# A change to a kernel

A Trainium2 kernel in raw Bass. Each change is traced through the code before it is run; then its result is given, and at the end why.

## The inputs

From the reference program:

~~~python
kernel_name = 'mk_sandwich_d1_jaxref_r8_5b6e8d'
~~~

The reference program's inputs, by name, type and shape:

~~~text
L0_attn_x: float32 [1, 2048, 128]
L0_attn_W_DQ: float32 [128, 32]
L0_attn_W_UQ: float32 [32, 128]
L0_attn_W_QR: float32 [32, 64]
L0_attn_W_DKV: float32 [128, 32]
L0_attn_W_UK: float32 [32, 128]
L0_attn_W_UV: float32 [32, 128]
L0_attn_W_KR: float32 [128, 4]
L0_attn_W_O: float32 [128, 128]
L0_ffn_w1_w: float32 [512, 128]
L0_ffn_w1_s: float32 [512]
L0_ffn_w2_w: float32 [512, 128]
L0_ffn_w2_s: float32 [512]
L0_ffn_h1_w: float32 [512, 512]
L0_ffn_h1_s: float32 [512]
L0_ffn_h2_w: float32 [512, 512]
L0_ffn_h2_s: float32 [512]
L0_ffn_w3_w: float32 [128, 512]
L0_ffn_w3_s: float32 [128]
~~~

## The kernel

This version passes the check below.

~~~python
from contextlib import ExitStack
import numpy as np
import concourse.bass as bass
from concourse import mybir
F32 = mybir.dt.float32
F32R = mybir.dt.float32r
BF16 = mybir.dt.bfloat16
ALU = mybir.AluOpType
ACT = mybir.ActivationFunctionType
S = 2048
D = 128
H, DH, DR = 16, 8, 4
DQK = DH + DR
LAT = 32
HID = 512
MB = HID // 128
TILE = 512
NT = S // TILE
NB = TILE // 128
KB = S // 128
NQ = H // 4
PARTS = 3
ROWS = PARTS * PARTS * DQK
VW = DH + 1
EPS = 1e-5
SCALE = 1.0 / float(np.sqrt(np.float32(DQK)))
HI = float(np.exp(80.0 * SCALE))
LO = float(np.exp(-80.0 * SCALE))
PBUF = 4
SLOTS = 3
def steps():
    out = []
    for t in range(NT):
        blocks = []
        for d in range(NB):
            blocks += [NB * t + d] + [t * d + n for n in range(t)] if DIAG_FIRST else [t * d + n for n in range(t)] + [NB * t + d]
        out += [(t, i, kb, max(0, kb - NB * t) * 128) for i, kb in enumerate(blocks)]
    return out
DIAG_FIRST = True
STEPS = steps()
NSTEP = len(STEPS)
KEYS_USED = [1 + max(s for s, (t, _, kb, _) in enumerate(STEPS) if t == NT - 1 and kb // NB == c) for c in range(NT)]
LAST = [NB * (t + 1) * (t + 2) // 2 for t in range(NT)]
EDGE = 7
EVACUATE, TURN, NORMALISE = 1, 3, 3
LAG = 2
SLOT = [h % SLOTS for h in range(2 * NSTEP)]
SLOT_USED = [max(u for u in range(h - 2 * NSTEP, h) if SLOT[u % (2 * NSTEP)] == SLOT[h]) + 1 for h in range(2 * NSTEP)]
LO_STEPS = (28, 30, 32)
LO_PIECES = len(LO_STEPS) * (NQ - 1)
LO_COLS = -(-(3 + 2 * MB) * HID // (LO_PIECES * 128)) * 128
LNB = 4
LN2_ORDER = [("att", 0), ("ffn", 0), ("att", 1), ("att", 2), ("ffn", 1), ("att", 3), ("ffn", 2), ("ffn", 3)]
LN2_NTH = {what: NT + n for n, what in enumerate(LN2_ORDER)}
LN2_SLOT = {what: (NT + n) % LNB for n, what in enumerate(LN2_ORDER)}
FFN_PLAN = [("h1", 1, 0), ("h1", 2, 0), ("h1", 3, 0), ("gate", 0, 1), ("up", 0, 1), ("gate", 1, 1), ("up", 1, 1), ("h2", 0, 0),
            ("gate", 2, 1), ("up", 2, 1), ("h2", 1, 0), ("gate", 3, 1), ("up", 3, 1), ("h2", 2, 0), ("h2", 3, 0),
            ("h1", 0, 1), ("down", 0, 0)]
FF_BANKS = 6
def ffn_counts():
    signals = {"mm": ("gate", "up", "h1", "h2", "down"), "act": ("gate", "h1", "h2", "down"), "dve": ("gate", "up"),
               "low": ("h1", "h2"), "u": ("up",)}
    at, total = {}, {}
    for kind, tiles in (("first", (1,)), ("mid", (0, 1)), ("last", (0,))):
        for name, stages in signals.items():
            n = 0
            for pos, (stage, m, tile) in enumerate(FFN_PLAN):
                if tile in tiles:
                    n += stage in stages
                    at[kind, name, pos] = n
            total[kind, name] = n
    return at, total
AT, TOTAL = ffn_counts()
def build(nc, x, wdown, wup, table, ident, mask, wo, w12, h12, w3, scales, out):
    with ExitStack() as ctx:
        def sb(name, shape, dt=F32, stack=ctx):
            return stack.enter_context(nc.sbuf_tensor(name, shape, dt))
        def sem(name):
            return ctx.enter_context(nc.semaphore(name))
        x_sb = sb("x_sb", [128, KB, D])
        attn = sb("attn", [128, KB, D])
        id_sb = sb("id_sb", [128, 128])
        wo_sb = sb("wo_sb", [128, D])
        sc_sb = sb("sc_sb", [128, 4 * MB + 1])
        w12h = sb("w12h", [128, 2, HID], F32R)
        h12h = sb("h12h", [128, 2, MB, HID], F32R)
        w3h = sb("w3h", [128, MB, D], F32R)
        w_lo = sb("w_lo", [128, LO_PIECES * LO_COLS], F32R)
        w12l = w_lo[:, 0:2 * HID].rearrange("p (g m) -> p g m", g=2)
        w3l = w_lo[:, 2 * HID:3 * HID].rearrange("p (k m) -> p k m", k=MB)
        h12l = w_lo[:, 3 * HID:11 * HID].rearrange("p (g k m) -> p g k m", g=2, k=MB)
        stat = sb("stat", [128, LNB, NB, 6])
        mv = sb("mv", [128, LNB, NB, 2])
        var_eps = sb("var_eps", [128, LNB, NB])
        rstd = sb("rstd", [128, LNB, NB])
        neg_half = sb("neg_half", [128, NB])
        lo_max = sb("lo_max", [128, LO_PIECES])
        lo_any = sb("lo_any", [128, 1])
        ones_col = sb("ones_col", [128, 1])
        lo_flag = sb("lo_flag", [1, 1])
        half_sc = sb("half_sc", [128, 2, MB])
        split = ExitStack()
        parts = [[sb(f"part{n}{b}", [128, PARTS, TILE], BF16, stack=split) for b in range(2)] for n in range(3)]
        resid = [[sb(f"resid{n}{b}", [128, TILE], stack=split) for b in range(2)] for n in range(3)]
        rope = [sb(f"rope{i}", [128, TILE], stack=split) for i in range(3)]
        split.close()
        x1 = sb("x1", [128, KB, D])
        yb = sb("yb", [128, 2, NB, D])
        attnT = sb("attnT", [128, TILE])
        xn2 = sb("xn2", [128, 2, NB, D])
        xTh = sb("xTh", [128, S], F32R)
        xTl = sb("xTl", [128, S], F32R)
        y_sb = sb("y_sb", [128, TILE])
        acc_sb = sb("acc_sb", [128, TILE])
        rcp = sb("rcp", [128, NB, 4])
        o_y = sb("o_y", [128, NB, D])
        att = ExitStack()
        w_raw = sb("w_raw", [128, 2 * MB * HID], stack=att)
        v_all = sb("v_all", [128, KB, NQ, 4 * VW], stack=att)
        v_quad = sb("v_quad", [128, KB, 4, VW], stack=att)
        k_st = sb("k_st", [ROWS, NT, 4 * TILE], BF16, stack=att)
        q_st = sb("q_st", [ROWS, NT, 4 * TILE], BF16, stack=att)
        msk = sb("msk", [128, 128], stack=att)
        zeros = sb("zeros", [128, NB * 4 * VW], stack=att)
        up_sb = sb("up_sb", [128, 512], F32R, stack=att)
        lo_rows = sb("lo_rows", [128, 1], stack=att)
        proj = ExitStack()
        wd_sb = sb("wd_sb", [128, 3 * 128], stack=proj)
        up_raw = sb("up_raw", [128, 512], stack=proj)
        xn = sb("xn", [128, KB, D], stack=proj)
        xnT = sb("xnT", [128, 2, TILE], stack=proj)
        tab = sb("tab", [128, NT, 2, TILE], stack=proj)
        up_hi = sb("up_hi", [128, 512], F32R, stack=proj)
        c_sb = [sb(f"c{i}_sb", [128, TILE], F32R, stack=proj) for i in range(2)]
        proj.close()
        p_sb = sb("p_sb", [128, PBUF, 4, TILE], stack=att)
        att.close()
        ffn = ExitStack()
        g_h = [sb(f"g{i}h", [128, MB, TILE], F32R, stack=ffn) for i in range(3)]
        g_l = [sb(f"g{i}l", [128, MB, TILE], F32R, stack=ffn) for i in range(3)]
        g_f = [sb(f"gf{i}", [128, TILE], stack=ffn) for i in range(4)]
        t_f = [sb(f"tf{i}", [128, TILE], stack=ffn) for i in range(2)]
        r_f = [sb(f"rf{i}", [128, TILE], stack=ffn) for i in range(2)]
        u_f = [sb(f"uf{i}", [128, TILE], stack=ffn) for i in range(2)]
        ffn.close()
        ps = ctx.enter_context(nc.psum_tensor("ps", [128, 8, TILE], F32))
        B_TR, B_C, B_RA, B_RB, B_QC, B_KC, B_V = 0, 1, 3, 4, 5, 6, 7
        B_ACC = 6
        B_MID = [7, 6, 6, 7]
        B_FLAG, B_XT, B_YT = 6, 6, 7
        qk_dram = [nc.dram_tensor(f"qk_parts{t}", [2, NQ, PARTS, DQK, 4, TILE], BF16).ap() for t in range(NT)]
        x_in = [sem(f"x_in{t}") for t in range(NT)]
        tab_in = [sem(f"tab_in{t}") for t in range(NT)]
        id_in = sem("id_in")
        wd_in = sem("wd_in")
        up_in = sem("up_in")
        late_in = sem("late_in")
        ffnw_in = [sem(f"ffnw_in{i}") for i in range(2)]
        up_split = sem("up_split")
        lo_rows_set = sem("lo_rows_set")
        ffnw_split = sem("ffnw_split")
        filled = sem("filled")
        stats_done = sem("stats_done")
        stats_seen = sem("stats_seen")
        mv_done = sem("mv_done")
        var_ready = sem("var_ready")
        rstd_ready = sem("rstd_ready")
        scales_ready = sem("scales_ready")
        xn_ready = sem("xn_ready")
        tr_done = sem("tr_done")
        xnT_ready = sem("xnT_ready")
        down_done = sem("down_done")
        c_hi = sem("c_hi")
        c_lo = sem("c_lo")
        up_done = sem("up_done")
        v_copied = sem("v_copied")
        rope_mul = sem("rope_mul")
        rope_done = sem("rope_done")
        part0 = [sem(f"part0_{n}") for n in range(3)]
        resid0 = [sem(f"resid0_{n}") for n in range(3)]
        part1 = [sem(f"part1_{n}") for n in range(3)]
        part2 = [sem(f"part2_{n}") for n in range(3)]
        parts_out = [sem(f"parts_out{t}") for t in range(NT)]
        k_in = [sem(f"k_in{t}") for t in range(NT)]
        q_in = [sem(f"q_in{t}") for t in range(NT)]
        v_in = sem("v_in")
        scores_done = sem("scores_done")
        exp_done = sem("exp_done")
        clip_done = sem("clip_done")
        pv_done = sem("pv_done")
        acc_zero = sem("acc_zero")
        acc_out = sem("acc_out")
        accT_done = sem("accT_done")
        rcp_done = sem("rcp_done")
        attn_done = sem("attn_done")
        lo_step = sem("lo_step")
        flag_mm = sem("flag_mm")
        flag_ready = sem("flag_ready")
        at_done = sem("at_done")
        attnT_ready = sem("attnT_ready")
        wo_done = sem("wo_done")
        y_copied = sem("y_copied")
        ln_sub = sem("ln_sub")
        ln_mul = sem("ln_mul")
        x1_ready = sem("x1_ready")
        xn2_sub = sem("xn2_sub")
        xn2_ready = sem("xn2_ready")
        t2_done = sem("t2_done")
        xTh_ready = sem("xTh_ready")
        xTl_ready = sem("xTl_ready")
        ff_mm = sem("ff_mm")
        ff_act = sem("ff_act")
        ff_dve = sem("ff_dve")
        g_low = sem("g_low")
        u_low = sem("u_low")
        uh_ready = sem("uh_ready")
        yT_done = sem("yT_done")
        o_ready = sem("o_ready")
        oy_copied = sem("oy_copied")
        o_out = sem("o_out")
        block = ctx.enter_context(nc.Block())
        DOWNS, UPS = 4, 5
        OUTS = 3 * PARTS
        FILLS = 6
        def run(extra, key):
            for what, *args in extra.get(key, []):
                what(*args)
        def run_between(extra, t, stage, m):
            if isinstance(t, int):
                run(extra, (t, stage, m))
        def ffn_tiles(eng, segment):
            segment(-1, "first", None)
            segment(0, "mid", "first")
            with eng.Fori(1, NT - 1) as t:
                segment(t, "mid", "mid")
            segment(NT - 1, "last", "mid")
        def products(kind):
            return [(pos, stage, m) for pos, (stage, m, _) in enumerate(FFN_PLAN) if (kind, "mm", pos) in AT]
        def base(name, t):
            return 0 if isinstance(t, int) and t < 0 else t * TOTAL["mid", name] + TOTAL["first", name]
        def done(name, t, kind, prev, pos, before=False):
            if not before:
                return base(name, t) + AT[kind, name, pos] if (kind, name, pos) in AT else None
            if prev is None or (prev, name, pos) not in AT:
                return None
            return base(name, t) - (TOTAL[prev, name] - AT[prev, name, pos])
        def gelu_buffer(pos):
            return [p for p, (stage, _, _) in enumerate(FFN_PLAN) if stage in ("h1", "h2")].index(pos) % len(g_f)
        def earlier(stages, pos, step, n_all):
            order = [p for p, (stage, _, _) in enumerate(FFN_PLAN) if stage in stages]
            i = order.index(pos) - step
            return order[i % n_all], i < 0
        def wait(eng, semaphore, value):
            if not isinstance(value, int) or value > 0:
                eng.wait_ge(semaphore, value)
        def quads(eng, step, tail):
            for s in range(EDGE):
                step(0, s)
            with eng.Fori(0, NQ - 1) as q:
                for s in range(EDGE, NSTEP):
                    step(q, s)
                for s in range(EDGE):
                    step(q + 1, s)
            for s in range(EDGE, NSTEP):
                step(NQ - 1, s)
            tail()
        @block.sync
        def _(sp):
            x_t = x.rearrange("o (t n p) d -> t p (o n) d", t=NT, p=128)
            def load_x(t):
                sp.dma_start(x_sb[:, NB * t:NB * (t + 1), :], x_t[t]).then_inc(x_in[t], 16)
            def load_table(t):
                sp.dma_start(tab[:, t, :, :], table[:, :, t * TILE:(t + 1) * TILE].rearrange("g p n -> p g n")).then_inc(tab_in[t], 16)
            load_x(0)
            sp.dma_start(id_sb[:], ident).then_inc(id_in, 16)
            sp.dma_start(wd_sb[:], wdown).then_inc(wd_in, 16)
            sp.dma_start(up_raw[:], wup).then_inc(up_in, 16)
            load_x(1)
            load_table(0)
            load_x(2)
            load_x(3)
            for t in range(1, NT):
                load_table(t)
            sp.dma_start(msk[:], mask).then_inc(late_in, 16)
            sp.dma_start(wo_sb[:], wo).then_inc(late_in, 16)
            sp.dma_start(sc_sb[:], scales).then_inc(late_in, 16)
            def load_q(quad, t):
                src = qk_dram[t][0, bass.ds(quad, 1)].rearrange("o i d h n -> (o i d) (h n)")
                sp.dma_start(q_st[:, t, :], src.unsqueeze(1).to_broadcast([PARTS * DQK, PARTS, 4 * TILE])).then_inc(q_in[t], 16)
            def load_k(quad, t):
                for i in range(PARTS):
                    src = qk_dram[t][1, bass.ds(quad, 1)].rearrange("o j d h n -> (o d) j (h n)")
                    sp.dma_start(k_st[i * PARTS * DQK:(i + 1) * PARTS * DQK, t, :], src).then_inc(k_in[t], 16)
            def load_first(t):
                sp.wait_ge(parts_out[t], 16 * OUTS)
                load_k(0, t)
                load_q(0, t)
            def store_part(t, n, i):
                sp.wait_ge((part0, part1, part2)[i][n], t + 1)
                if n < 2:
                    dst = qk_dram[t][n, :, i, 0:DH]
                else:
                    dst = qk_dram[t][:, :, i, DH:DQK].rearrange("x q d h n -> (x q) d h n")
                sp.dma_start(dst.rearrange("q d h n -> q (d h) n"), parts[n][t % 2][:, i, :]).then_inc(parts_out[t], 16)
            for t in range(NT):
                for n, i in ((0, 0), (1, 0), (0, 1), (1, 1), (2, 0), (0, 2), (1, 2), (2, 1), (2, 2)):
                    store_part(t, n, i)
                if t > 0:
                    load_first(t - 1)
            load_first(NT - 1)
            sp.dma_start(w_raw[:, 0:2 * HID].rearrange("p (g m) -> p g m", g=2), w12.rearrange("g p m -> p g m")).then_inc(ffnw_in[0], 16)
            sp.dma_start(w_raw[:, 2 * HID:2 * HID + MB * D].rearrange("p (k m) -> p k m", k=MB),
                         w3.rearrange("(k p) m -> p k m", p=128)).then_inc(ffnw_in[0], 16)
            sp.wait_ge(ffnw_split, 4)
            sp.dma_start(w_raw[:, :].rearrange("p (g k m) -> p g k m", g=2, k=MB),
                         h12.rearrange("g (k p) m -> p g k m", p=128)).then_inc(ffnw_in[1], 16)
            with sp.Fori(0, NQ - 1) as q:
                for t in range(NT - 1):
                    sp.wait_ge(scores_done, q * (2 * NSTEP) + 2 * LAST[t])
                    load_q(q + 1, t)
                for c in range(NT):
                    sp.wait_ge(scores_done, q * (2 * NSTEP) + 2 * KEYS_USED[c])
                    load_k(q + 1, c)
                load_q(q + 1, NT - 1)
            out_t = out.rearrange("o (n p) d -> p (o n) d", p=128)
            def store(t):
                sp.dma_start(out_t[:, bass.ds(t * NB, NB), :], x1[:, bass.ds(t * NB, NB), :]).then_inc(o_out, 16)
            with sp.Fori(0, NT - 1) as t:
                sp.wait_ge(o_ready, t + 2)
                store(t)
            sp.wait_ge(o_ready, NT + 1)
            store(NT - 1)
            sp.wait_ge(o_out, 16 * NT)
        @block.gpsimd
        def _(pool):
            pool.memset(neg_half[:], -0.5).then_inc(filled, 1)
            pool.memset(v_all[:], 1.0).then_inc(filled, 1)
            pool.memset(zeros[:], 0.0).then_inc(filled, 1)
            pool.memset(ones_col[:], 1.0).then_inc(filled, 1)
            pool.memset(w_lo[:, 11 * HID:].bitcast(F32), 0.0).then_inc(filled, 1)
            pool.wait_ge(filled, 5)
            def inverse_root(nth, slot):
                pool.wait_ge(var_ready, nth + 1)
                pool.tensor_tensor(rstd[:, slot, :], var_eps[:, slot, :], neg_half[:], ALU.pow).then_inc(rstd_ready, 1)
            def last_part(n, t):
                pool.wait_ge(part1[n], t + 1)
                pool.tensor_tensor(parts[n][t % 2][:, 2, :], resid[n][t % 2][:], parts[n][t % 2][:, 1, :],
                                   ALU.subtract).then_inc(part2[n], 1)
            inverse_root(0, 0)
            inverse_root(1, 1)
            pool.wait_ge(up_split, 1)
            pool.tensor_tensor(up_sb[:], up_raw[:], up_hi[:].bitcast(F32), ALU.subtract).then_inc(up_split, 1)
            inverse_root(2, 2)
            inverse_root(3, 3)
            for t in range(NT):
                pool.wait_ge(rope_mul, t + 1)
                wait(pool, resid0[2], t)
                pool.tensor_tensor(rope[2][:], rope[0][:], rope[1][:], ALU.add).then_inc(rope_done, 1)
                for n in range(3):
                    last_part(n, t)
            def v_stage(quad, c):
                return pool.tensor_tensor(v_quad[:, NB * c:NB * (c + 1), :, :].rearrange("p k h v -> p k (h v)"),
                                          v_all[:, NB * c:NB * (c + 1), bass.ds(quad, 1), :].rearrange("p k o v -> p k (o v)"),
                                          zeros[:].rearrange("p (k v) -> p k v", k=NB), ALU.add)
            pool.wait_ge(v_copied, NT)
            for c in range(NT):
                v_stage(0, c).then_inc(v_in, 1)
            raw12 = w_raw[:, 0:2 * HID].rearrange("p (g m) -> p g m", g=2)
            raw3 = w_raw[:, 2 * HID:2 * HID + MB * D].rearrange("p (k m) -> p k m", k=MB)
            rawh = w_raw[:, :].rearrange("p (g k m) -> p g k m", g=2, k=MB)
            pool.wait_ge(ffnw_in[0], 32)
            def hi(dst, src):
                flat = zeros[:, 0:1]
                for _ in range(len(src.shape) - 2):
                    flat = flat.unsqueeze(1)
                pool.tensor_tensor(dst, src, flat.to_broadcast(src.shape), ALU.add).then_inc(ffnw_split, 1)
            hi(w12h[:], raw12)
            hi(w3h[:], raw3)
            pool.wait_ge(ffnw_split, 2)
            pool.tensor_tensor(w12l, raw12, w12h[:].bitcast(F32), ALU.subtract).then_inc(ffnw_split, 1)
            pool.tensor_tensor(w3l, raw3, w3h[:].bitcast(F32), ALU.subtract).then_inc(ffnw_split, 1)
            pool.wait_ge(ffnw_in[1], 16)
            hi(h12h[:], rawh)
            pool.wait_ge(ffnw_split, 5)
            pool.tensor_tensor(h12l, rawh, h12h[:].bitcast(F32), ALU.subtract).then_inc(ffnw_split, 1)
            with pool.Fori(0, NQ - 1) as q:
                for c in range(NT):
                    pool.wait_ge(pv_done, q * NSTEP + KEYS_USED[c])
                    v_stage(q + 1, c).then_inc(v_in, 1)
            def normalised_add(dst, res, src, y, slot, nth, ready):
                pool.tensor_tensor(y, src, mv[:, slot, :, 0:1].to_broadcast([128, NB, D]), ALU.subtract).then_inc(ln_sub, 1)
                pool.wait_ge(ln_sub, nth + 1)
                pool.tensor_tensor(y, y, rstd[:, slot, :].unsqueeze(2).to_broadcast([128, NB, D]), ALU.mult).then_inc(ln_mul, 1)
                pool.wait_ge(ln_mul, nth + 1)
                pool.tensor_tensor(dst, res, y, ALU.add).then_inc(ready, 1)
            def root(what):
                inverse_root(LN2_NTH[what], LN2_SLOT[what])
            def make_x1(t):
                y, blocks = yb[:, t % 2, :, :], slice(NB * t, NB * (t + 1))
                pool.wait_ge(rstd_ready, LN2_NTH["att", t] + 1)
                normalised_add(x1[:, blocks, :], x_sb[:, blocks, :], y, y, LN2_SLOT["att", t], t, x1_ready)
            def make_xn2(t):
                what = ("ffn", t)
                root(what)
                slot, y, src = LN2_SLOT[what], xn2[:, t % 2, :, :], x1[:, NB * t:NB * (t + 1), :]
                pool.wait_ge(rstd_ready, LN2_NTH[what] + 1)
                wait(pool, t2_done, t - 1)
                pool.tensor_tensor(y, src, mv[:, slot, :, 0:1].to_broadcast([128, NB, D]), ALU.subtract).then_inc(xn2_sub, 1)
                pool.wait_ge(xn2_sub, t + 1)
                pool.tensor_tensor(y, y, rstd[:, slot, :].unsqueeze(2).to_broadcast([128, NB, D]), ALU.mult).then_inc(xn2_ready, 1)
            root(("att", 0))
            make_x1(0)
            make_xn2(0)
            root(("att", 1))
            make_x1(1)
            root(("att", 2))
            make_x1(2)
            pool.sem_inc(o_ready, 1)
            between = {(-1, 3): [(make_xn2, 1), (root, ("att", 3)), (make_x1, 3), (root, ("ffn", 2)), (root, ("ffn", 3))]}
            def gpsimd_segment(t, kind, prev):
                if prev == "mid":
                    inverse_root(t + (3 * NT - 1), 0)
                    pool.wait_ge(rstd_ready, t + 3 * NT)
                    pool.wait_ge(oy_copied, t)
                    o = x1[:, bass.ds((t - 1) * NB, NB), :]
                    normalised_add(o, o, o_y[:], o_y[:], 0, t + (NT - 1), o_ready)
                for pos, stage, m in products(kind):
                    if stage == "up":
                        pool.wait_ge(uh_ready, done("u", t, kind, prev, pos))
                        pool.tensor_tensor(g_l[0][:, m, :], u_f[m % 2][:], g_h[0][:, m, :].bitcast(F32), ALU.subtract).then_inc(u_low, 1)
                        if isinstance(t, int):
                            run(between, (t, m))
            ffn_tiles(pool, gpsimd_segment)
            inverse_root(4 * NT - 1, 0)
        @block.scalar
        def _(act):
            def rope_part(n, t):
                if n == 0:
                    act.wait_ge(rope_done, t + 1)
                    act.activation(parts[2][t % 2][:, 0, :], rope[2][:], ACT.Copy).then_inc(part0[2], 1)
                else:
                    second_part(2, t)
            def second_part(n, t):
                act.wait_ge(resid0[n], t + 1)
                act.activation(parts[n][t % 2][:, 1, :], resid[n][t % 2][:], ACT.Copy).then_inc(part1[n], 1)
            def copy_xnT(t):
                act.wait_ge(tr_done, t + 1)
                wait(act, down_done, DOWNS * (t - 1))
                act.activation(xnT[:, t % 2, :], ps[:, B_TR, :], ACT.Copy).then_inc(xnT_ready, 1)
            act.wait_ge(up_in, 16)
            act.wait_ge(lo_rows_set, 2)
            act.activation(up_hi[:], up_raw[:], ACT.Copy, scale=lo_rows[:]).then_inc(up_split, 1)
            copy_xnT(0)
            for t in range(NT):
                for i in range(2):
                    act.wait_ge(down_done, DOWNS * t + i + 1)
                    wait(act, up_done, UPS * t)
                    act.activation(c_sb[i][:], ps[:, B_C + i, :], ACT.Copy).then_inc(c_hi, 1)
                    if t > 0:
                        rope_part(i, t - 1)
                if t + 1 < NT:
                    copy_xnT(t + 1)
                if t > 1:
                    act.wait_ge(parts_out[t - 2], 16 * OUTS)
                for n in range(2):
                    act.wait_ge(up_done, UPS * t + (1, 4)[n])
                    act.activation(parts[n][t % 2][:, 0, :], ps[:, (B_QC, B_KC)[n], :], ACT.Copy).then_inc(part0[n], 1)
                act.wait_ge(up_done, UPS * t + 5)
                act.wait_ge(filled, 2)
                act.activation(v_all[:, NB * t:NB * (t + 1), :, :].rearrange("p n q (h v) -> p n (q h) v", v=VW)[:, :, :, 0:DH],
                               ps[:, B_V, :].rearrange("p (n h v) -> p n h v", n=NB, v=DH), ACT.Copy).then_inc(v_copied, 1)
                for n in range(2):
                    second_part(n, t)
            rope_part(0, NT - 1)
            rope_part(1, NT - 1)
            act.wait_ge(rope_mul, NT)
            act.wait_ge(up_done, UPS * NT)
            def exps(q, s):
                t, nth, kb, c0 = STEPS[s]
                wait(act, pv_done, q * NSTEP + (s - PBUF + 1))
                for half in range(2):
                    h = 2 * s + half
                    act.wait_ge(scores_done, q * (2 * NSTEP) + (h + 1))
                    slot = 2 * SLOT[h]
                    act.activation(p_sb[:, s % PBUF, 2 * half:2 * half + 2, c0:], ps[:, slot:slot + 2, c0:],
                                   ACT.Exp, scale=SCALE).then_inc(exp_done, 1)
            quads(act, exps, lambda: None)
            def evacuate_last():
                act.wait_ge(pv_done, NQ * NSTEP)
                act.wait_ge(accT_done, NQ * NT - 1)
                act.activation(acc_sb[:], ps[:, B_ACC + (NT - 1) % 2, :], ACT.Copy).then_inc(acc_out, 1)
            def ffn_input_hi(t):
                act.wait_ge(t2_done, t + 1)
                act.activation(xTh[:, t * TILE:(t + 1) * TILE], ps[:, B_XT, :], ACT.Copy).then_inc(xTh_ready, 1)
            def copy_attnT(t):
                act.wait_ge(at_done, t + 1)
                act.wait_ge(wo_done, t)
                act.activation(attnT[:], ps[:, B_MID[t], :], ACT.Copy).then_inc(attnT_ready, 1)
            between = {(-1, "gate", 0): [(evacuate_last,)], (-1, "gate", 3): [(copy_attnT, NT - 1)], (0, "h1", 1): [(ffn_input_hi, 1)]}
            act.wait_ge(scales_ready, 1)
            def scalar_segment(t, kind, prev):
                for pos, stage, m in products(kind):
                    if stage == "up":
                        continue
                    act.wait_ge(ff_mm, done("mm", t, kind, prev, pos))
                    bank = ps[:, pos % FF_BANKS, :]
                    if stage == "gate":
                        other, before = earlier(("gate",), pos, 2, MB)
                        used = done("dve", t, kind, prev, other, before)
                        if used is not None:
                            act.wait_ge(ff_dve, used)
                        act.activation(t_f[m % 2][:], bank, ACT.Tanh, scale=half_sc[:, 0, m:m + 1]).then_inc(ff_act, 1)
                    elif stage == "down":
                        if not isinstance(t, int) or t > 0:
                            act.wait_ge(yT_done, t)
                        act.activation(y_sb[:], bank, ACT.Copy, scale=sc_sb[:, 4 * MB:4 * MB + 1]).then_inc(ff_act, 1)
                    else:
                        k, gen = {"h1": (2, 1), "h2": (3, 2)}[stage]
                        other, before = earlier(("h1", "h2"), pos, len(g_f), 2 * MB)
                        used = done("low", t, kind, prev, other, before)
                        if used is not None:
                            act.wait_ge(g_low, used)
                        scale = sc_sb[:, k * MB + m:k * MB + m + 1]
                        act.activation(g_f[gelu_buffer(pos)][:], bank, ACT.Gelu, scale=scale)
                        act.activation(g_h[gen][:, m, :], bank, ACT.Gelu, scale=scale).then_inc(ff_act, 1)
                    run_between(between, t, stage, m)
            ffn_tiles(act, scalar_segment)
        @block.vector
        def _(dve):
            def stats(src, nth, slot):
                for n in range(NB):
                    i = dve.bn_stats(stat[:, slot, n, :], src(n))
                i.then_inc(stats_done, 1)
                dve.wait_ge(stats_done, nth + 1)
                if not isinstance(nth, int):
                    dve.sem_inc(stats_seen, 1)
                for n in range(NB):
                    i = dve.bn_aggr(mv[:, slot, n, :], stat[:, slot, n, :])
                i.then_inc(mv_done, 1)
                dve.wait_ge(mv_done, nth + 1)
                dve.tensor_scalar(var_eps[:, slot, :], mv[:, slot, :, 1], EPS, None, ALU.add).then_inc(var_ready, 1)
            def apply_x(dst, src, nth, slot):
                dve.wait_ge(rstd_ready, nth + 1)
                for n in range(NB):
                    i = dve.tensor_scalar(dst(n), src(n), mv[:, slot, n, 0:1], rstd[:, slot, n:n + 1], ALU.subtract, ALU.mult)
                return i
            def stats_x(t):
                dve.wait_ge(x_in[t], 16)
                stats(lambda n: x_sb[:, NB * t + n, :], t, t)
            def norm_x(t):
                apply_x(lambda n: xn[:, NB * t + n, :], lambda n: x_sb[:, NB * t + n, :], t, t).then_inc(xn_ready, 1)
            def residual(n, t):
                dve.wait_ge(part0[n], t + 1)
                wait(dve, part2[n], t - 1)
                src = ps[:, (B_QC, B_KC)[n], :] if n < 2 else rope[2][:]
                dve.tensor_tensor(resid[n][t % 2][:], src, parts[n][t % 2][:, 0, :], ALU.subtract).then_inc(resid0[n], 1)
            dve.memset(lo_rows[:], 0.0).then_inc(lo_rows_set, 1)
            dve.wait_ge(lo_rows_set, 1)
            for g in (1, 3):
                i = dve.memset(lo_rows[32 * g:32 * g + 32, :], 1.0)
            i.then_inc(lo_rows_set, 1)
            stats_x(0)
            stats_x(1)
            norm_x(0)
            norm_x(1)
            stats_x(2)
            stats_x(3)
            for t in range(NT):
                for i in range(2):
                    dve.wait_ge(c_hi, t * 2 + i + 1)
                    dve.tensor_tensor(c_sb[i][64:128, :], ps[64:128, B_C + i, :], c_sb[i][64:128, :].bitcast(F32),
                                      ALU.subtract).then_inc(c_lo, 1)
                if t > 0:
                    residual(2, t - 1)
                dve.wait_ge(tab_in[t], 16)
                dve.wait_ge(down_done, DOWNS * t + 4)
                dve.wait_ge(up_done, UPS * t + 3)
                wait(dve, rope_done, t)
                dve.tensor_tensor(rope[0][:], ps[:, B_RA, :], tab[:, t, 0, :], ALU.mult)
                dve.tensor_tensor(rope[1][:], ps[:, B_RB, :], tab[:, t, 1, :], ALU.mult).then_inc(rope_mul, 1)
                residual(0, t)
                residual(1, t)
                if t + 2 < NT:
                    norm_x(t + 2)
            dve.wait_ge(resid0[1], NT)
            dve.memset(ps[:, B_ACC, :], 0.0).then_inc(acc_zero, 1)
            residual(2, NT - 1)
            dve.wait_ge(v_copied, NT)
            dve.memset(ps[:, B_ACC + 1, :], 0.0).then_inc(acc_zero, 1)
            dve.wait_ge(late_in, 48)
            dve.tensor_scalar(half_sc[:, 0, :], sc_sb[:, 0:MB], 0.5, None, ALU.mult)
            dve.scalar_tensor_tensor(half_sc[:, 1, :], sc_sb[:, 0:MB], 0.5, sc_sb[:, MB:2 * MB], ALU.mult, ALU.mult).then_inc(scales_ready, 1)
            def clip(q, s, half):
                t, nth, kb, c0 = STEPS[s]
                dve.wait_ge(exp_done, q * (2 * NSTEP) + (2 * s + half + 1))
                p = p_sb[:, s % PBUF, 2 * half:2 * half + 2, :]
                if kb < NB * t:
                    i = dve.tensor_scalar(p, p, LO, HI, ALU.max, ALU.min)
                else:
                    d = p[:, :, c0:c0 + 128]
                    i = dve.scalar_tensor_tensor(d, d, LO, msk[:].unsqueeze(1).to_broadcast([128, 2, 128]), ALU.max, ALU.min)
                    if c0 + 128 < TILE:
                        r = p[:, :, c0 + 128:]
                        i = dve.tensor_scalar(r, r, LO, HI, ALU.max, ALU.min)
                i.then_inc(clip_done, 1)
            def evacuate(q, t):
                dve.wait_ge(pv_done, q * NSTEP + LAST[t])
                wait(dve, accT_done, q * NT + t)
                dve.tensor_copy(acc_sb[:], ps[:, B_ACC + t % 2, :]).then_inc(acc_out, 1)
            def normalise(q, t):
                dve.wait_ge(accT_done, q * NT + (t + 1))
                bank = ps[:, B_ACC + t % 2, :].rearrange("p (n h v) -> p n h v", n=NB, h=4)
                dve.reciprocal(rcp[:], bank[:, :, :, DH]).then_inc(rcp_done, 1)
                dve.wait_ge(rcp_done, q * NT + (t + 1))
                dst = attn[:, NB * t:NB * (t + 1), bass.ds(q * (4 * DH), 4 * DH)].rearrange("p n (h v) -> p n h v", h=4)
                dve.tensor_tensor(dst, bank[:, :, :, 0:DH], rcp[:].unsqueeze(3).to_broadcast([128, NB, 4, DH]), ALU.mult).then_inc(attn_done, 1)
            def largest_lo(q, i):
                dve.wait_ge(ffnw_split, 6)
                n = q * len(LO_STEPS) + i
                dve.tensor_reduce(lo_max[:, bass.ds(n, 1)], w_lo[:, bass.ds(n * LO_COLS, LO_COLS)].bitcast(F32), mybir.AxisListType.X,
                                  ALU.max, apply_absolute_value=True).then_inc(lo_step, 1)
            def all_lo():
                dve.wait_ge(lo_step, LO_PIECES)
                dve.tensor_reduce(lo_any[:], lo_max[:], mybir.AxisListType.X, ALU.max).then_inc(lo_step, 1)
            def any_lo():
                dve.wait_ge(lo_step, LO_PIECES + 1)
                dve.tensor_scalar(lo_any[:], lo_any[:], 0.0, None, ALU.is_gt).then_inc(lo_step, 1)
            def copy_attnT(t):
                dve.wait_ge(at_done, t + 1)
                wait(dve, wo_done, t)
                dve.tensor_copy(attnT[:], ps[:, B_MID[t], :]).then_inc(attnT_ready, 1)
            def take_y(t):
                dve.wait_ge(wo_done, t + 1)
                wait(dve, x1_ready, t - 1)
                dve.tensor_copy(yb[:, t % 2, :, :].rearrange("p n d -> p (n d)"), ps[:, B_MID[t], :]).then_inc(y_copied, 1)
            def stats_att(t):
                dve.wait_ge(y_copied, t + 1)
                stats(lambda n: yb[:, t % 2, n, :], LN2_NTH["att", t], LN2_SLOT["att", t])
            def stats_ffn(t):
                dve.wait_ge(x1_ready, t + 1)
                stats(lambda n: x1[:, t * NB + n, :], LN2_NTH["ffn", t], LN2_SLOT["ffn", t])
            def norm_ffn(t):
                wait(dve, t2_done, t - 1)
                apply_x(lambda n: xn2[:, t % 2, n, :], lambda n: x1[:, t * NB + n, :], LN2_NTH["ffn", t], LN2_SLOT["ffn", t]).then_inc(xn2_ready, 1)
            def ffn_input(t):
                cols = slice(t * TILE, (t + 1) * TILE)
                dve.wait_ge(t2_done, t + 1)
                if t != 1:
                    dve.tensor_copy(xTh[:, cols], ps[:, B_XT, :]).then_inc(xTh_ready, 1)
                dve.wait_ge(xTh_ready, t + 1)
                dve.tensor_tensor(xTl[:, cols], ps[:, B_XT, :], xTh[:, cols].bitcast(F32), ALU.subtract).then_inc(xTl_ready, 1)
            def copy_flag():
                dve.wait_ge(flag_mm, 1)
                dve.tensor_copy(lo_flag[:], ps[0:1, B_FLAG, 0:1]).then_inc(flag_ready, 1)
            vector_extra = {
                (1, 3): [(all_lo,)], (1, 4): [(any_lo,)], (1, 6): [(copy_flag,)], (2, 4): [(copy_attnT, 0)], (2, 6): [(take_y, 0)],
(3, 0): [(stats_att, 0)], (3, 4): [(copy_attnT, 1)], (3, 5): [(stats_ffn, 0)],(3, 6): [(take_y, 1)], (3, 7): [(stats_att, 1)], (3, 9): [(ffn_input, 0)], (3, 11): [(copy_attnT, 2)],(3, 13): [(take_y, 2)], (3, 14): [(stats_att, 2)]}
            def vector_step(q, s):
                t, nth, kb, c0 = STEPS[s]
                for half in range(2):
                    clip(q, s, half)
                if isinstance(q, int) and q == NQ - 1:
                    run(vector_extra, (t, nth))
                elif s in LO_STEPS:
                    largest_lo(q, LO_STEPS.index(s))
                prev = isinstance(q, int) and q == 0
                if s == EVACUATE and not prev:
                    evacuate(q - 1, NT - 1)
                if s == NORMALISE and not prev:
                    normalise(q - 1, NT - 1)
                if t > 0 and nth == EVACUATE:
                    evacuate(q, t - 1)
                if t > 0 and nth == NORMALISE:
                    normalise(q, t - 1)
            quads(dve, vector_step, lambda: None)
            between = {
                (-1, "up", 2): [(normalise, NQ - 1, NT - 1)], (-1, "up", 3): [(stats_ffn, 1)], (-1, "h1", 0): [(take_y, 3), (stats_att, 3)],
                (0, "h1", 1): [(ffn_input, 1)], (0, "h1", 2): [(stats_ffn, 2)], (0, "h1", 3): [(stats_ffn, 3)], (0, "up", 1): [(norm_ffn, 2)],
                (0, "h2", 2): [(ffn_input, 2)], (0, "h2", 3): [(norm_ffn, 3)], (0, "down", 0): [(ffn_input, 3)]}
            def output_stats(t):
                dve.wait_ge(yT_done, t + 1)
                dve.wait_ge(o_ready, t + 1)
                if not isinstance(t, int) or t < NT - 1:
                    dve.tensor_copy(o_y[:].rearrange("p n d -> p (n d)"), ps[:, B_YT, :]).then_inc(oy_copied, 1)
                stats(lambda n: ps[:, B_YT, n * D:(n + 1) * D], t + 3 * NT, 0)
            def vector_segment(t, kind, prev):
                for pos, stage, m in products(kind):
                    bank = ps[:, pos % FF_BANKS, :]
                    if stage == "gate":
                        dve.wait_ge(ff_act, done("act", t, kind, prev, pos))
                        dve.scalar_tensor_tensor(r_f[m % 2][:], t_f[m % 2][:], 1.0, bank, ALU.add, ALU.mult).then_inc(ff_dve, 1)
                    elif stage == "up":
                        dve.wait_ge(ff_mm, done("mm", t, kind, prev, pos))
                        dve.wait_ge(ff_dve, done("dve", t, kind, prev, pos - 1))
                        other, before = earlier(("up",), pos, 2, MB)
                        used = done("u", t, kind, prev, other, before)
                        if used is not None:
                            dve.wait_ge(u_low, used)
                        dve.scalar_tensor_tensor(u_f[m % 2][:], bank, half_sc[:, 1, m:m + 1], r_f[m % 2][:], ALU.mult, ALU.mult).then_inc(ff_dve, 1)
                        dve.wait_ge(ff_dve, done("dve", t, kind, prev, pos))
                        dve.tensor_copy(g_h[0][:, m, :], u_f[m % 2][:]).then_inc(uh_ready, 1)
                    elif stage in ("h1", "h2"):
                        gen = {"h1": 1, "h2": 2}[stage]
                        dve.wait_ge(ff_act, done("act", t, kind, prev, pos))
                        dve.tensor_tensor(g_l[gen][:, m, :], g_f[gelu_buffer(pos)][:], g_h[gen][:, m, :].bitcast(F32),
                                          ALU.subtract).then_inc(g_low, 1)
                    run_between(between, t, stage, m)
                    if pos == 0 and prev == "mid":
                        output_stats(t - 1)
            ffn_tiles(dve, vector_segment)
            output_stats(NT - 1)
            last = slice(NB * (NT - 1), NB * NT)
            apply_x(lambda n: o_y[:, n, :], lambda n: ps[:, B_YT, n * D:(n + 1) * D], 4 * NT - 1, 0).then_inc(ln_mul, 1)
            dve.wait_ge(ln_mul, 2 * NT)
            dve.tensor_tensor(x1[:, last, :], x1[:, last, :], o_y[:], ALU.add).then_inc(o_ready, 1)
        @block.tensor
        def _(pe):
            def transpose4(bank, src):
                for n in range(NB):
                    i = pe.transpose(ps[:, bank, n * 128:(n + 1) * 128], src(n), id_sb[:])
                return i
            def turn_x(t):
                pe.wait_ge(xn_ready, t + 1)
                wait(pe, xnT_ready, t)
                transpose4(B_TR, lambda n: xn[:, NB * t + n, :]).then_inc(tr_done, 1)
            pe.wait_ge(id_in, 16)
            turn_x(0)
            pe.wait_ge(wd_in, 16)
            for t in range(NT):
                pe.wait_ge(xnT_ready, t + 1)
                wait(pe, c_lo, t * 2)
                for i in range(2):
                    pe.matmul(ps[:, B_C + i, :], wd_sb[:, i * 128:(i + 1) * 128], xnT[:, t % 2, :], start=True, stop=True).then_inc(down_done, 1)
                wait(pe, rope_mul, t)
                for i in range(2):
                    pe.matmul(ps[64:128, B_RA + i, :], wd_sb[:, 256 + i * 64:256 + (i + 1) * 64], xnT[:, t % 2, :],
                              start=True, stop=True).then_inc(down_done, 1)
                if t + 1 < NT:
                    turn_x(t + 1)
                pe.wait_ge(up_split, 2)
                pe.wait_ge(c_lo, t * 2 + 1)
                wait(pe, resid0[0], t)
                pe.matmul(ps[:, B_QC, :], up_sb[:, 0:128], c_sb[0][:], start=True, stop=True).then_inc(up_done, 1)
                for i in range(2):
                    pe.matmul(ps[0:64, B_RA + i, :], up_sb[:, 128 + i * 64:128 + (i + 1) * 64], c_sb[0][:],
                              start=True, stop=True).then_inc(up_done, 1)
                pe.wait_ge(c_lo, t * 2 + 2)
                wait(pe, resid0[1], t)
                pe.matmul(ps[:, B_KC, :], up_sb[:, 256:384], c_sb[1][:], start=True, stop=True).then_inc(up_done, 1)
                wait(pe, v_copied, t)
                for n in range(NB):
                    i = pe.matmul(ps[:, B_V, n * 128:(n + 1) * 128], c_sb[1][:, n * 128:(n + 1) * 128], up_sb[:, 384:512], start=True, stop=True)
                i.then_inc(up_done, 1)
            def scores(q, h):
                s, half = h // 2, h % 2
                t, nth, kb, c0 = STEPS[s]
                if nth == 0 and half == 0:
                    pe.wait_ge(q_in[t], (q + 1) * 16)
                if kb == NB * t and half == 0:
                    pe.wait_ge(k_in[t], (q + 1) * (16 * PARTS))
                wait(pe, exp_done, q * (2 * NSTEP) + SLOT_USED[h])
                for j in range(2):
                    head = (2 * half + j) * TILE
                    key = head + (kb % NB) * 128
                    i = pe.matmul(ps[:, 2 * SLOT[h] + j, c0:], k_st[:, kb // NB, key:key + 128],
                                  q_st[:, t, head + c0:head + TILE], start=True, stop=True)
                i.then_inc(scores_done, 1)
            def weigh(q, s):
                t, nth, kb, c0 = STEPS[s]
                if isinstance(q, int) and q == 0 and nth == 0 and t < 2:
                    pe.wait_ge(acc_zero, t + 1)
                pe.wait_ge(clip_done, q * (2 * NSTEP) + (2 * s + 2))
                if kb == NB * t:
                    pe.wait_ge(v_in, q * NT + (t + 1))
                if nth == 0:
                    wait(pe, attn_done, q * NT + (t - 1))
                    if isinstance(q, int) and q == NQ - 1 and t > 1:
                        pe.wait_ge(*{2: (flag_ready, 1), 3: (y_copied, 1)}[t])
                for j in range(4):
                    i = pe.matmul(ps[32 * j:32 * j + VW, B_ACC + t % 2, c0:], v_quad[:, kb, j, :], p_sb[:, s % PBUF, j, c0:],
                                  start=(nth == 0), stop=(nth == NB * (t + 1) - 1))
                i.then_inc(pv_done, 1)
            def turn(q, t):
                pe.wait_ge(acc_out, q * NT + (t + 1))
                transpose4(B_ACC + t % 2, lambda n: acc_sb[:, n * 128:(n + 1) * 128]).then_inc(accT_done, 1)
            def turn_attn(t):
                pe.wait_ge(attn_done, (NQ - 1) * NT + (2, 3, 3, 4)[t])
                transpose4(B_MID[t], lambda n: attn[:, t * NB + n, :]).then_inc(at_done, 1)
            def project(t):
                pe.wait_ge(late_in, 48)
                pe.wait_ge(attnT_ready, t + 1)
                for n in range(NB):
                    i = pe.matmul(ps[:, B_MID[t], n * D:(n + 1) * D], attnT[:, n * 128:(n + 1) * 128], wo_sb[:], start=True, stop=True)
                i.then_inc(wo_done, 1)
            def turn_x1(t, bank_free):
                pe.wait_ge(*bank_free)
                pe.wait_ge(xn2_ready, t + 1)
                transpose4(B_XT, lambda n: xn2[:, t % 2, n, :]).then_inc(t2_done, 1)
            def flag_sum():
                pe.wait_ge(lo_step, LO_PIECES + 2)
                pe.wait_ge(attn_done, (NQ - 1) * NT + 1)
                pe.matmul(ps[0:1, B_FLAG, 0:1], lo_any[:], ones_col[:], start=True, stop=True).then_inc(flag_mm, 1)
            def then(semaphore, value, what, *args):
                pe.wait_ge(semaphore, value)
                what(*args)
            tensor_extra = {
                (1, 6): [(flag_sum,)], (2, 4): [(turn_attn, 0)], (2, 6): [(project, 0)],(3, 4): [(turn_attn, 1)], (3, 6): [(project, 1)],
                (3, 9): [(turn_x1, 0, (y_copied, 2))], (3, 11): [(then, xTl_ready, 1, turn_attn, 2)], (3, 13): [(project, 2)]}
            def tensor_step(q, s):
                first = isinstance(q, int) and q == 0
                scores(q, 2 * s)
                scores(q, 2 * s + 1)
                if s >= LAG:
                    weigh(q, s - LAG)
                elif not first:
                    weigh(q - 1, NSTEP + s - LAG)
                t, nth, _, _ = STEPS[s]
                if s == TURN and not first:
                    turn(q - 1, NT - 1)
                if t > 0 and nth == TURN:
                    turn(q, t - 1)
                if isinstance(q, int) and q == NQ - 1:
                    run(tensor_extra, (t, nth))
            def tensor_tail():
                for s in range(NSTEP - LAG, NSTEP):
                    weigh(NQ - 1, s)
            pe.wait_ge(xnT_ready, NT)
            pe.wait_ge(c_lo, 2 * NT)
            pe.wait_ge(rope_mul, NT)
            pe.wait_ge(resid0[0], NT)
            quads(pe, tensor_step, tensor_tail)
            def product(bank, terms, with_lo):
                n, last = 0, (4 if with_lo else 2) * len(terms) - 1
                for ready, wh, wl, ah, al in terms:
                    if ready is not None:
                        pe.wait_ge(*ready)
                    for w, v in ((wh, ah), (wh, al), (wl, ah), (wl, al))[:4 if with_lo else 2]:
                        i = pe.matmul(ps[:, bank, :], w, v, start=(n == 0), stop=(n == last))
                        n += 1
                i.then_inc(ff_mm, 1)
            between = {
                (-1, "up", 1): [(turn, NQ - 1, NT - 1)], (-1, "up", 3): [(turn_attn, 3)], (-1, "h1", 0): [(project, 3)],
                (0, "h1", 1): [(turn_x1, 1, (y_copied, 3))],
                (0, "h2", 2): [(turn_x1, 2, (xTl_ready, 2))], (0, "down", 0): [(turn_x1, 3, (xTl_ready, 3))]}
            def turn_output(t):
                last = isinstance(t, int) and t == NT - 1
                pe.wait_ge(ff_act, base("act", t) + TOTAL["last" if last else "mid", "act"])
                pe.wait_ge(mv_done, t + 3 * NT)
                transpose4(B_YT, lambda n: y_sb[:, n * 128:(n + 1) * 128]).then_inc(yT_done, 1)
            def tensor_segment(with_lo):
                def segment(t, kind, prev):
                    for pos, stage, m in products(kind):
                        bank = pos % FF_BANKS
                        here = [p for p, _, _ in products(kind) if p < pos and p % FF_BANKS == bank]
                        there = [p for p, _, _ in products(prev) if p % FF_BANKS == bank]
                        if here or there:
                            p = (here or there)[-1]
                            name = "dve" if FFN_PLAN[p][0] in ("gate", "up") else "act"
                            pe.wait_ge({"dve": ff_dve, "act": ff_act}[name], done(name, t, kind, prev, p, not here))
                        else:
                            used = [h for h in range(2 * NSTEP) if SLOT[h] == bank // 2][-1]
                            pe.wait_ge(exp_done, (NQ - 1) * (2 * NSTEP) + (used + 1))
                        cols = slice(m * 128, (m + 1) * 128)
                        low = base("low", t)
                        if stage in ("gate", "up"):
                            g = ("gate", "up").index(stage)
                            tok = bass.ds((t + 1) * TILE, TILE)
                            pe.wait_ge(xTl_ready, t + 2)
                            terms = [(None, w12h[:, g, cols], w12l[:, g, cols], xTh[:, tok], xTl[:, tok])]
                        elif stage == "h1":
                            terms = [((u_low, base("u", t) + (k + 1)) if m == 0 else None, h12h[:, 0, k, cols], h12l[:, 0, k, cols],
                                      g_h[0][:, k, :], g_l[0][:, k, :]) for k in range(MB)]
                        elif stage == "h2":
                            terms = [((g_low, low + k) if m == 0 else None, h12h[:, 1, k, cols], h12l[:, 1, k, cols],
                                      g_h[1][:, k, :], g_l[1][:, k, :]) for k in range(MB)]
                        else:
                            h2 = [p for p, (s, _, _) in enumerate(FFN_PLAN) if s == "h2"]
                            terms = [((g_low, low + AT[kind, "low", h2[k]]), w3h[:, k, :], w3l[:, k, :],
                                      g_h[2][:, k, :], g_l[2][:, k, :]) for k in range(MB)]
                        product(bank, terms, with_lo)
                        run_between(between, t, stage, m)
                        if pos == 0 and prev == "mid":
                            turn_output(t - 1)
                return segment
            pe.wait_ge(flag_ready, 1)
            flag = pe.value_load(lo_flag[0:1, 0:1].bitcast(mybir.dt.int32))
            with pe.If(flag != 0):
                ffn_tiles(pe, tensor_segment(True))
                turn_output(NT - 1)
            with pe.Else():
                ffn_tiles(pe, tensor_segment(False))
                turn_output(NT - 1)
def kernel(L0_attn_x, L0_attn_W_DQ, L0_attn_W_UQ, L0_attn_W_QR, L0_attn_W_DKV, L0_attn_W_UK, L0_attn_W_UV,
           L0_attn_W_KR, L0_attn_W_O, L0_ffn_w1_w, L0_ffn_w1_s, L0_ffn_w2_w, L0_ffn_w2_s, L0_ffn_h1_w, L0_ffn_h1_s,
           L0_ffn_h2_w, L0_ffn_h2_s, L0_ffn_w3_w, L0_ffn_w3_s):
    import concourse.bacc as bacc
    from concourse.bass_utils import run_bass_kernel_spmd
    a = np.asarray
    content = np.arange(H * DH).reshape(NQ, 4, DH).transpose(0, 2, 1).reshape(-1)
    rope = np.arange(H * DR).reshape(NQ, 4, DR).transpose(0, 2, 1).reshape(-1)
    dim = rope % DR
    uq, qr, uk, kr = a(L0_attn_W_UQ), a(L0_attn_W_QR), a(L0_attn_W_UK), a(L0_attn_W_KR)
    wup = np.concatenate([uq[:, content], qr[:, rope], qr[:, rope ^ 1], uk[:, content], a(L0_attn_W_UV)], axis=1)
    inv = np.float32(10000.0) ** (-np.arange(0, DR, 2, dtype=np.float32) / np.float32(DR))
    angle = (np.arange(S, dtype=np.float32)[:, None] * inv).T.astype(np.float64)
    cos = np.repeat(np.cos(angle), 2, axis=0)
    sin = np.repeat(np.sin(angle), 2, axis=0) * np.array([-1.0, 1.0, -1.0, 1.0])[:, None]
    arrays = {
        "x": a(L0_attn_x),
        "wdown": np.concatenate([np.tile(a(L0_attn_W_DQ), (1, 4)), np.tile(a(L0_attn_W_DKV), (1, 4)), kr[:, dim], kr[:, dim ^ 1]], axis=1),
        "wup": np.tile(wup, (4, 1)),
        "table": np.stack([np.tile(cos[dim], (2, 1)), np.tile(sin[dim], (2, 1))]).astype(np.float32),
        "ident": np.eye(128, dtype=np.float32),
        "mask": np.where(np.arange(128)[None, :] >= np.arange(128)[:, None], np.float32(HI), np.float32(0)),
        "wo": a(L0_attn_W_O),
        "w12": np.stack([a(L0_ffn_w1_w).T, a(L0_ffn_w2_w).T]),
        "h12": np.stack([a(L0_ffn_h1_w).T, a(L0_ffn_h2_w).T]),
        "w3": a(L0_ffn_w3_w).T,
"scales": np.concatenate([a(v).reshape(-1, 128) for v in (L0_ffn_w1_s, L0_ffn_w2_s, L0_ffn_h1_s, L0_ffn_h2_s, L0_ffn_w3_s)]).T,
    }
    nc = bacc.Bacc("TRN2", target_bir_lowering=False, num_devices=1)
    ins, args = {}, {}
    for name, v in arrays.items():
        v = np.ascontiguousarray(v)
        ins["in_" + name] = v
        args[name] = nc.dram_tensor("in_" + name, v.shape, F32, kind="ExternalInput").ap()
    args["out"] = nc.dram_tensor("out", (1, S, D), F32, kind="ExternalOutput").ap()
    build(nc, **args)
    r = run_bass_kernel_spmd(nc, [ins], core_ids=[0])
    return r.results[0]["out"]
~~~

## The check

Each version is built for the chip and then run in the instruction-level simulator with its race detector on. The run must end, and the outputs must be finite and agree with the reference within bounds. A version can fail by a data race, a semaphore race, a deadlock, NaN or inf, wrong values, a read of memory that it has not written, or a refusal by the build. The simulator fills memory that was never written with NaN and refuses most reads of bytes that still belong to an earlier tile. The race detector takes semaphore waits and drains, with what follows from them, as order. Queue order serves between TensorE's matmuls and transposes, except in the row-tile case below; on another engine it does not order a compute instruction's write after an earlier compute instruction's read, whatever the distance. It also counts as data races, when nothing orders them, two engines on one PSUM bank and 32-partition quadrant, reads included; two matmuls from different row tiles of one tiling mode into one bank and quadrant; and two Pool instructions in which different Q7 cores both read or both write the same 16 partitions, the cores being counted from each operand's start partition. A wait on an engine's compute instruction covers its earlier compute instructions. Most reads of SBUF or PSUM bytes last written under another tensor's name are refused, padding included.

## Change 1, to the kernel above

~~~diff
--- before.py
+++ after.py
@@ -654,7 +654,7 @@
                 dve.tensor_copy(lo_flag[:], ps[0:1, B_FLAG, 0:1]).then_inc(flag_ready, 1)
             vector_extra = {
                 (1, 3): [(all_lo,)], (1, 4): [(any_lo,)], (1, 6): [(copy_flag,)], (2, 4): [(copy_attnT, 0)], (2, 6): [(take_y, 0)],
-(3, 0): [(stats_att, 0)], (3, 4): [(copy_attnT, 1)], (3, 5): [(stats_ffn, 0)],(3, 6): [(take_y, 1)], (3, 7): [(stats_att, 1)], (3, 9): [(ffn_input, 0)], (3, 11): [(copy_attnT, 2)],(3, 13): [(take_y, 2)], (3, 14): [(stats_att, 2)]}
+(3, 0): [(stats_att, 0)], (3, 3): [(copy_attnT, 1)], (3, 5): [(stats_ffn, 0)],(3, 6): [(take_y, 1)], (3, 7): [(stats_att, 1)], (3, 9): [(ffn_input, 0)], (3, 10): [(copy_attnT, 2)],(3, 12): [(take_y, 2)], (3, 13): [(stats_att, 2)]}
             def vector_step(q, s):
                 t, nth, kb, c0 = STEPS[s]
                 for half in range(2):
@@ -805,7 +805,7 @@
                 what(*args)
             tensor_extra = {
                 (1, 6): [(flag_sum,)], (2, 4): [(turn_attn, 0)], (2, 6): [(project, 0)],(3, 4): [(turn_attn, 1)], (3, 6): [(project, 1)],
-                (3, 9): [(turn_x1, 0, (y_copied, 2))], (3, 11): [(then, xTl_ready, 1, turn_attn, 2)], (3, 13): [(project, 2)]}
+                (3, 10): [(turn_x1, 0, (y_copied, 2))], (3, 11): [(then, xTl_ready, 1, turn_attn, 2)], (3, 13): [(project, 2)]}
             def tensor_step(q, s):
                 first = isinstance(q, int) and q == 0
                 scores(q, 2 * s)
~~~

### Trace

1. Hunk one, `vector_extra`: `copy_attnT(1)` moves from (3, 4) to (3, 3); `copy_attnT(2)` from (3, 11) to (3, 10); `take_y(2)` from (3, 13) to (3, 12); `stats_att(2)` from (3, 14) to (3, 13). These touch `attnT`, `yb`, `stat`, PSUM bank 6 (`B_MID[1]` and `B_MID[2]` are both 6), and `at_done`, `wo_done`, `attnT_ready`, `y_copied`. Hunk two, `tensor_extra`: `turn_x1(0)` moves from (3, 9) to (3, 10). It touches bank 6 (`B_XT`), `xn2`, `t2_done` and a wait on `y_copied` >= 2.

2. Step numbers. `STEPS` has 4, 8, 12 and 16 entries for t = 0 to 3, so t = 3 begins at s = 24 and (3, n) is s = 24 + n. The extras run only with Python integer q = 3. That covers s >= 7, in the final static loop of `quads`, so (3, 3) is s = 27 there.

3. Hunk two. Does moving `turn_x1(0)` starve the Vector queue at (3, 9)? `ffn_input(0)` there waits `t2_done` >= 1, now given by TensorE at s = 34. TensorE first does `scores(3, 68)` and `scores(3, 69)`, whose `SLOT_USED` reaches exps of h = 65 and 66, steps 32 and 33. It then does `weigh(3, 32)`, which waits for the clips of step 32. The Vector queue clips step 33 before reaching `ffn_input(0)`, and the exp of step 33 waits `pv_done` only up to step 29 and scores already issued. `y_copied` >= 2 comes from `take_y(1)` at (3, 6). No cycle here.

4. Third tile, `copy_attnT(2)` at Vector s = 34. It waits `at_done` >= 3, from `(then, xTl_ready, 1, turn_attn, 2)` at TensorE s = 35. That needs `weigh(3, 33)`, clips of step 33 (done), scores with exps up to step 34 (h = 70 and 71 reuse h = 67 and 68), and `xTl_ready` 1 from (3, 9), which is earlier on Vector. `turn_attn(2)` asks `attn_done` >= 12 + 3 = 15. With `normalise(3, 2)` at (3, 3), that would be long past. This placement closes by itself.

5. `take_y(2)` at s = 36 waits `wo_done` >= 3, from `project(2)` at TensorE s = 37. Before it come `weigh(3, 35)`, needing clips of step 35, and scores needing exps up to step 36. Vector has clipped step 36 before the extra. `attnT_ready` 3 was given at s = 34. No cycle. `stats_att(2)` at s = 37 waits `y_copied` >= 3, given one step before on the same queue.

6. The first tile moved, `copy_attnT(1)` at Vector (3, 3). Who gives `at_done` >= 2? `dve.wait_ge(at_done, t + 1)` with t = 1 needs the second `turn_attn`, as `turn_attn(0)` at (2, 4) gave 1. `turn_attn(1)` sits at TensorE (3, 4) and begins `pe.wait_ge(attn_done, (NQ - 1) * NT + (2, 3, 3, 4)[t])`, so `attn_done` >= 12 + 3 = 15.

7. Who raises `attn_done` to 15? Only `normalise` increments it, once per call. Quads 0 to 2 give 12, the twelfth being `normalise(2, 3)` at s = 3 of quad 3. Then `normalise(3, 0)` at (1, 3) gives 13, `normalise(3, 1)` at (2, 3) gives 14, and `normalise(3, 2)` at (3, 3) gives 15.

8. Order inside `vector_step` at s = 27: the two `clip` calls, then `run(vector_extra, (t, nth))`, and only afterwards `if t > 0 and nth == NORMALISE: normalise(q, t - 1)`. So `copy_attnT(1)` stands ahead of `normalise(3, 2)`. Could the latter pass it? The Trainium skill states that VectorE's queue is strict FIFO, and this wait stands in its own instruction stream. At the previous (3, 4) placement `normalise(3, 2)` was already issued; now it is not.

9. The cycle: Vector waits `at_done` >= 2; TensorE waits `attn_done` >= 15 in `turn_attn(1)`; that fifteenth increment lies behind Vector's wait. No other engine increments either semaphore. ScalarE's own `copy_attnT` serves only tile 3 and increments `attnT_ready`. ScalarE soon stalls too, on `scores_done` and `pv_done`.

10. Does anything fail before s = 27 of quad 3? Everything ahead of it is unchanged: the extras at (3, 0) and below keep their places, and the FFN weight work on Pool is untouched. The moved accesses to bank 6 are never reached, as `copy_attnT(1)` is the first moved item.

11. Weighing: the cycle of step 9 holds on every schedule, since it rests on program order of two queues and on exact counts. The other moves close. The forecast is a run that stops in the last quad, with VectorE at `at_done` >= 2 and TensorE at `attn_done` >= 15.

Verdict before the run: it deadlocks (chance of passing: 2 in 100).

### Result

The version deadlocked.

~~~text
DeadlockException: Deadlock detected!
simulate(): machine quiescent with 53 timeline(s) still parked — deadlock:
  core 0 I-1186: parked on SemWait { wait: SyncWait { sync_type: semaphore, id: 159, ant_name: Some("scores_done"), wait_mode: sem_ge_imm, wait_value: Some(299), wait_reg: None }, receive_overhead_ns: 8 }
  core 0 I-2235: parked on SemWait { wait: SyncWait { sync_type: semaphore, id: 171, ant_name: Some("at_done"), wait_mode: sem_ge_imm, wait_value: Some(2), wait_reg: None }, receive_overhead_ns: 11 }
  core 0 I-372: parked on SemWait { wait: SyncWait { sync_type: semaphore, id: 121, ant_name: Some("var_ready"), wait_mode: sem_ge_imm, wait_value: Some(6), wait_reg: None }, receive_overhead_ns: 35 }
  core 0 I-3826: parked on SemWait { wait: SyncWait { sync_type: semaphore, id: 167, ant_name: Some("attn_done"), wait_mode: sem_ge_imm, wait_value: Some(15), wait_reg: None }, receive_overhead_ns: 29 }
[cut]
~~~

## Trying a fix

Step 9 found it: VectorE is parked on `at_done` >= 2 in `copy_attnT(1)`, TensorE on `attn_done` >= 15 in `turn_attn(1)`. ScalarE's `scores_done` >= 299 and Pool's `var_ready` >= 6 only follow. The message is cut. `copy_attnT(1)` must run after `normalise(3, 2)`.

~~~diff
--- before.py
+++ after.py
@@ -655,5 +655,5 @@
             vector_extra = {
                 (1, 3): [(all_lo,)], (1, 4): [(any_lo,)], (1, 6): [(copy_flag,)], (2, 4): [(copy_attnT, 0)], (2, 6): [(take_y, 0)],
-(3, 0): [(stats_att, 0)], (3, 3): [(copy_attnT, 1)], (3, 5): [(stats_ffn, 0)],(3, 6): [(take_y, 1)], (3, 7): [(stats_att, 1)], (3, 9): [(ffn_input, 0)], (3, 10): [(copy_attnT, 2)],(3, 12): [(take_y, 2)], (3, 13): [(stats_att, 2)]}
+(3, 0): [(stats_att, 0)], (3, 4): [(copy_attnT, 1)], (3, 5): [(stats_ffn, 0)],(3, 6): [(take_y, 1)], (3, 7): [(stats_att, 1)], (3, 9): [(ffn_input, 0)], (3, 10): [(copy_attnT, 2)],(3, 12): [(take_y, 2)], (3, 13): [(stats_att, 2)]}
             def vector_step(q, s):
                 t, nth, kb, c0 = STEPS[s]
~~~

At (3, 4) `normalise(3, 2)` is already issued, so `attn_done` reaches 15 and `turn_attn(1)` can run. The risk is the moves that the deadlock hid. VectorE now waits at s = 33, 34 and 36 for TensorE work at s = 34, 35 and 37, which needs clips only through steps 32, 33 and 35. Bank 6 stays guarded by `y_copied`, `xTl_ready` and `at_done`, and the order of the statistics is unchanged. A pass is very likely. Chance of passing: 95 in 100.

The patched version passed the check.

The pass confirms that `copy_attnT(1)` at (3, 4) ends the deadlock, and that the other four moves run together without a deadlock or a race; no run tested each alone. The patched version was not run on a chip. The patch cures the fault and adds no wait. It gives up one move of the change, the earlier `copy_attnT(1)`. The code shows no second place with this slip.

## Why change 1 failed

The rule comes from the code: an engine's program runs its waits in order, and `vector_step` calls `run(vector_extra, (t, nth))` before `normalise(q, t - 1)`. An extra at (3, 3) therefore cannot wait for anything that needs `normalise(3, 2)`. Before the change nothing but the step number protected the pair: (3, 4) comes one step after that call.

The Trainium skill's page on debugging hangs lists an unsatisfiable set of semaphore waits as a cause of hangs, so a chip would likely hang too (not run).

The trace in hindsight. The forecast was right. Step 8 decided it, with the counts of steps 6 and 7.
Step 9 is false in one part: ScalarE stalls "on `scores_done` and `pv_done`". Its `pv_done` wait for step 29 is 120 + 26 = 146, met by `weigh(3, 25)`, which TensorE issues at s = 27; ScalarE parks on `scores_done` alone.
The failing run never reached the later moves. The patched version keeps them and passes, which bears out the closings in steps 3 to 5.

To carry over. When a wait moves to an earlier step in one engine's schedule, check the order inside that step's body as well, and count whether an increment the awaited engine itself needs is now issued behind the wait.
